# A change to a kernel

A Trainium2 kernel in raw Bass. Each change is traced through the code before it is run; then its result is given, and at the end why.

## The inputs

From the reference program:

~~~python
kernel_name = 'mk_decoder_preln_d2_seqx_r4_d5b6ad'
~~~

The reference program's inputs, by name, type and shape:

~~~text
x: float32 [4, 512, 256]
ctx_512: float32 [4, 1024, 128]
L0_attn_Wq: float32 [256, 256]
L0_attn_bq: float32 [256]
L0_attn_Wk: float32 [256, 256]
L0_attn_bk: float32 [256]
L0_attn_Wv: float32 [256, 256]
L0_attn_bv: float32 [256]
L0_xattn_Wk: float32 [256, 256]
L0_xattn_bk: float32 [256]
L0_xattn_Wq: float32 [256, 256]
L0_xattn_bq: float32 [256]
L0_xattn_Wv: float32 [256, 256]
L0_xattn_bv: float32 [256]
L0_xattn_Wck: float32 [128, 256]
L0_xattn_bck: float32 [256]
L0_xattn_Wcq: float32 [256, 256]
L0_xattn_bcq: float32 [256]
L0_xattn_Wcv: float32 [128, 256]
L0_xattn_bcv: float32 [256]
L0_xattn_Wp: float32 [256, 256]
L0_xattn_bp: float32 [256]
L0_ffn_weight: float32 [256, 256]
L0_ffn_bias: float32 [256]
L1_attn_W_qkv: float32 [256, 768]
L1_attn_b_qkv: float32 [768]
L1_attn_W_out: float32 [256, 256]
L1_attn_b_out: float32 [256]
L1_attn_w_sur: float32 [256]
L1_attn_b_sur: float32 []
L1_attn_threshold: float32 []
L1_xattn_ln1_g: float32 [256]
L1_xattn_ln1_b: float32 [256]
L1_xattn_ln2_g: float32 [256]
L1_xattn_ln2_b: float32 [256]
L1_xattn_a1_wq: float32 [16, 256, 32]
L1_xattn_a1_wk: float32 [16, 256, 32]
L1_xattn_a1_wv: float32 [16, 256, 32]
L1_xattn_a1_li1_w: float32 [512, 256]
L1_xattn_a1_li1_b: float32 [256]
L1_xattn_a1_lnx_g: float32 [256]
L1_xattn_a1_lnx_b: float32 [256]
L1_xattn_a1_lny_g: float32 [256]
L1_xattn_a1_lny_b: float32 [256]
L1_xattn_a1_ln3_g: float32 [256]
L1_xattn_a1_ln3_b: float32 [256]
L1_xattn_a1_li2_w: float32 [256, 1024]
L1_xattn_a1_li2_b: float32 [1024]
L1_xattn_a1_li3_w: float32 [1024, 256]
L1_xattn_a1_li3_b: float32 [256]
L1_xattn_a2_wq: float32 [16, 256, 32]
L1_xattn_a2_wk: float32 [16, 128, 32]
L1_xattn_a2_wv: float32 [16, 128, 32]
L1_xattn_a2_li1_w: float32 [512, 256]
L1_xattn_a2_li1_b: float32 [256]
L1_xattn_a2_lnx_g: float32 [256]
L1_xattn_a2_lnx_b: float32 [256]
L1_xattn_a2_lny_g: float32 [128]
L1_xattn_a2_lny_b: float32 [128]
L1_xattn_a2_ln3_g: float32 [256]
L1_xattn_a2_ln3_b: float32 [256]
L1_xattn_a2_li2_w: float32 [256, 1024]
L1_xattn_a2_li2_b: float32 [1024]
L1_xattn_a2_li3_w: float32 [1024, 256]
L1_xattn_a2_li3_b: float32 [256]
L1_ffn_Wg: float32 [256, 8]
L1_ffn_bg: float32 [8]
L1_ffn_W1: float32 [8, 256, 1024]
L1_ffn_b1: float32 [8, 1024]
L1_ffn_W2: float32 [8, 1024, 256]
L1_ffn_b2: float32 [8, 256]
~~~

## The kernel

This version passes the check below. Parts that the changes do not touch are left out, as marked.

~~~python
from contextlib import ExitStack, contextmanager
import concourse.bass as bass
from concourse import mybir
F32 = mybir.dt.float32
BF16 = mybir.dt.bfloat16
U32 = mybir.dt.uint32
ALU = mybir.AluOpType
ACT = mybir.ActivationFunctionType
AX = mybir.AxisListType
P = 128
B, T, C = 4, 512, 256
TC, CC = 1024, 128
QT, KT, CT = T // P, C // P, TC // P
H, J = 16, 4
HG, W = H // J, 32
D16 = C // H
BANK = 512
EPS = 1e-5
BIG, FAR = 1e30, 2e9
F = 4 * C
FT = F // P
NE = 8
# ... lines 23 to 27 left out
        ctx.enter_context(nc.allow_non_contiguous_dma(reason="bias vectors to columns, once"))
        psum = ctx.enter_context(nc.psum_tensor("psum", [P, 8, BANK], F32))
        x5 = nc.dram_tensor("x_after_layers", [B, P, QT, C], F32, kind="Internal").ap()
        ident = ctx.enter_context(nc.sbuf_tensor("ident", [P, P], F32))
        nhalf = ctx.enter_context(nc.sbuf_tensor("nhalf", [P, QT * QT], F32))
# ... lines 33 to 40 left out
def stage(nc, tag, *names):
    with ExitStack() as s:
        sems = [s.enter_context(nc.semaphore(f"{tag}_{n}")) for n in names]
        with nc.Block() as block:
            yield (block, *sems)
        nums = sorted(x.num for x in sems)
        while nums:
            n = next((i for i, v in enumerate(nums) if v != nums[0] + i), len(nums))
            nc.all_engine_barrier(sems_to_clear=range(nums[0], nums[0] + n))
            nums = nums[n:]
def chained(eng, sem):
    count = [0]
    def then(ins):
        count[0] += 1
        ins.then_inc(sem, 1)
        eng.wait_ge(sem, count[0])
    return then
def norm_stats(nc, tag, src, stats, mv, rstd, eps_var, nhalf, n, sems):
    chain, var_ready, rstd_ready = sems
    def on_vector(dve, then, i=0, src=src, row=None):
# ... lines 61 to 74 left out
    def on_pool(pool, i=0):
        pool.wait_ge(var_ready, i + 1)
        pool.tensor_tensor(rstd[:, 0:n], eps_var[:, 0:n], nhalf[:, 0:n], ALU.pow).then_inc(rstd_ready, 1)
    return on_vector, on_pool
def decoder_layers(nc, es, dram, x5, psum, ident, nhalf, b1c):
    def sb(name, shape, dt=F32):
        return es.enter_context(nc.sbuf_tensor(name, shape, dt))
# ... lines 82 to 101 left out
    rows = sb("rows", [P, 11, C])
    R = {n: rows[:, i, :] for i, n in enumerate(
# ... lines 104 to 107 left out
    Ccol, at, column_of = {}, 0, {}
# ... lines 109 to 131 left out
    stats, mv = sb("stats", [P, CT, 6]), sb("mv", [P, CT, 2])
    eps_var, rstd = sb("eps_var", [P, CT]), sb("rstd", [P, CT])
# ... lines 134 to 137 left out
    V = vbig[:, 0:QT * H * W].rearrange("p (k n) -> p k n", k=QT)
# ... lines 139 to 265 left out
        then(dve.tensor_reduce(amax, s3, AX.X, ALU.max, apply_absolute_value=True))
# ... lines 267 to 286 left out
        def _(dve):
            then = chained(dve, dc)
            then(dve.tensor_tensor(colB[:, 0, :], colB[:, 0, :], colB[:, 1, :], ALU.add))
            quantise(dve, then, xa[:, 0:KT, :], KT, xo[:, 0:KT, :], xh[:, 0:KT, :],
                     work[:, 0:KT * C].rearrange("p (t n) -> p t n", t=KT), amax[:, 0:16], scale[:, 0:16], rscale[:, 0:16])
            dve.sem_inc(quant, 1)
        @block.tensor
        def _(pe):
            pe.transpose(psum[:, KT, 0:n_cols], vectors, ident[0:n_cols, 0:n_cols])
            pe.transpose(psum[:, KT + 1, 0:NE * FT], expert_biases, ident[0:NE * FT, 0:NE * FT])
            pe.wait_ge(quant, 1)
            for n in range(KT):
                for k in range(KT):
                    last = pe.transpose(psum[:, k, n * P:(n + 1) * P], xa[:, n, k * P:(k + 1) * P], ident[:, :])
            last.then_inc(turned, 1)
        @block.scalar
        def _(act):
            act.wait_ge(turned, 1)
            act.copy(wC[:, :, :], psum[:, 0:KT, 0:C])
            act.copy(cols[:, 0:n_cols], psum[:, KT, 0:n_cols])
            act.copy(b1c[:, :, :].rearrange("p e f -> p (e f)"), psum[:, KT + 1, 0:NE * FT])
    def keep_running(pe, times, bank, at=3 * P):
        for _ in range(times):
# ... lines 310 to 313 left out
        jobs, before, loading = first or ((), None, None)
# ... lines 315 to 322 left out
                def _(sp):
                    loading(sp)
            @block.gpsimd
            def _(pool):
                if before is not None:
                    before(pool, chained(pool, pc))
                    pool.sem_inc(prepared, 1)
                for i in range(len(passes)):
                    on_pool(pool, i)
# ... lines 332 to 406 left out
    def products(tag, jobs, before=None, start_wait=None, storing=None):
        on = {"act": [j for j in jobs if j[0] == "act"], "dve": [j for j in jobs if j[0] == "dve"]}
# ... lines 409 to 415 left out
            def _(pe):
                if start_wait is not None:
                    pe.wait_ge(*start_wait)
                for i, (_e, pairs, n, _f) in enumerate(jobs):
                    if i >= 8:
                        e, count = place[i - 8]
                        pe.wait_ge(free[e], count)
                    for k, (lhsT, rhs) in enumerate(pairs):
                        last = pe.matmul(psum[:, i % 8, 0:n], lhsT, rhs, start=(k == 0),
                                         stop=(k == len(pairs) - 1))
                    last.then_inc(summed, 1)
# ... lines 427 to 432 left out
            def _(act):
                evacuate(act, "act")
            @block.vector
            def _(dve):
                if before is not None:
                    dve.wait_ge(prepared, 1)
                evacuate(dve, "dve")
            @block.gpsimd
            def _(pool):
                if before is not None:
                    before(pool, chained(pool, pc))
                    pool.sem_inc(prepared, 1)
            if storing is not None:
                @block.sync
                def _(sp):
                    for t in range(QT):
                        sp.wait_ge(dve_free, t + 1)
                        storing(sp, t).then_inc(stored, 16)
                    sp.wait_ge(stored, 16 * QT)
# ... lines 452 to 474 left out
        at = turn_at[0] + 1 + 4
# ... lines 476 to 486 left out
        kts, halves, scale = n_keys // P, n_keys // BANK, W ** -0.5
        order = list(range(kts))[::-1] if anti else list(range(kts))
# ... lines 489 to 511 left out
        for i, (kind, g, u) in enumerate(events):
# ... lines 513 to 523 left out
        before = list(range(n_before))
        early, during = spread_events(turn_at, kts)
        in_a_quad, since, asked = 3 if terms is None else 2, 0, 0
        then_event = []
        for kind, _g, _h in jobs[len(first):]:
# ... lines 529 to 534 left out
        at = nm * W // 2
        found, at = scr[:, at:at + 2 * nm], at + 2 * nm
# ... lines 537 to 793 left out
    def narrow_heads(tag, q, k, v, V, n_keys, QTg, KTg, MQ, MK, causal=False, add=None):
        (wq, bq, srcQ), (wk, bk, srcK), wv = q, k, v
        kts, halves, scale = n_keys // P, n_keys // BANK, D16 ** -0.5
# ... lines 797 to 814 left out
        for i, (kind, g, u) in enumerate(events):
# ... lines 816 to 822 left out
        before = list(range(n_before))
        early, during = spread_events(turn_at, kts)
        in_a_quad, since, asked = 3, 0, 0
        then_event = []
        for kind, _g, _h in jobs[len(first):]:
# ... lines 828 to 854 left out
        with stage(nc, tag, "projected", "taken", "split_by_pool", "stored", "placed_a", "placed_b", "measured", "freed",
# ... lines 856 to 879 left out
            def _(pe):
# ... lines 881 to 901 left out
                def event(i):
# ... lines 903 to 912 left out
                    if kind == "quad":
# ... lines 914 to 919 left out
                        for j in range(J):
                            r = W * j
                            last = pe.matmul(psum[:, 4 + j, 0:n], QTg[r:r + W, g, t * P:(t + 1) * P],
                                             KTg[r:r + W, g, h * BANK:h * BANK + n], start=not causal, stop=True,
                                             skip_group_check=True)
# ... lines 925 to 932 left out
                    pe.matmul(ring(i)[:, 0:n], MQ[0:ROWS, g % 2, j, t * P:(t + 1) * P],
                              MK[0:ROWS, g % 2, j, h * BANK:h * BANK + n], start=not causal, stop=True,
                              skip_group_check=True).then_inc(measured, 1)
# ... lines 936 to 1022 left out
            def _(pool):
# ... lines 1024 to 1030 left out
                if causal:
                    for n, (g, kt) in enumerate(steps):
                        for p in range(2):
# ... lines 1034 to 1036 left out
                            pool.affine_select(d, d, [[0, 2], [1, P]], ALU.is_ge, 0.0, base=0,
                                               channel_multiplier=-1).then_inc(masked, 1)
# ... lines 1039 to 1100 left out
    def divide(dve, then, g, spread_in, divided, g0=0, add=None):
# ... lines 1102 to 1111 left out
    e.Ccol, e.R, e.ROWS, e.V, e.Vc, e.add_rows, e.amax = \
        Ccol, R, ROWS, V, Vc, add_rows, amax
    e.whole_heads, e.stack, e.colQK, e.nhalf, e.minus_one = whole_heads, stack, colQK, nhalf, minus_one
# ... lines 1115 to 1117 left out
    e.dram, e.hT, e.ident, e.into_rows, e.load_qkv = \
# ... lines 1119 to 1121 left out
    e.mv, e.eps_var, e.rstd = mv, eps_var, rstd
# ... lines 1123 to 1126 left out
    e.parts2, e.prob, e.products, e.psum,  e.quantise, e.stats, e.hide_below = \
# ... lines 1128 to 1136 left out
    e.w_li2, e.w_li3, e.w_sur, e.work, e.x, e.x5, e.xT = \
# ... lines 1138 to 1140 left out
    with nc.Fori(0, B, hint_back_edge=True) as b:
# ... lines 1142 to 1144 left out
        def _(sp):
            sp.wait_ge(slot_loaded[0], 48)
            sp.wait_ge(rows_in, 32)
def batch(e, b):
    nc, dram, psum, R, Ccol, ident = e.nc, e.dram, e.psum, e.R, e.Ccol, e.ident
    x, xh, xa, xo, xT, yT2, yT = e.x, e.xh, e.xa, e.xo, e.xT, e.yT2, e.yT
    one = bass.ds(b, 1)
# ... lines 1152 to 1174 left out
    x5 = e.x5[one].rearrange("o p t c -> p (o t) c")
# ... lines 1176 to 1181 left out
def twice_normed(e, first, gain, turns):
    nc, psum, ident, x, xh, xa = e.nc, e.psum, e.ident, e.x, e.xh, e.xa
    stats, mv, eps_var, rstd = e.stats, e.mv, e.eps_var, e.rstd
# ... lines 1185 to 1187 left out
    with stage(nc, "Do", "prepared", "joined", "added", "dc", "var_ready", "rstd_ready", "normed", "turned") as (
# ... lines 1189 to 1205 left out
        def _(act):
            for h in range(2):
                act.wait_ge(turned, h + 1)
                for target, g, b_ in turns:
                    for k in range(KT):
                        act.activation(target[:, k, h * N:(h + 1) * N], psum[:, h, k * N:(k + 1) * N], ACT.Identity,
                                       bias=b_[:, k:k + 1], scale=g[:, k:k + 1])
        @block.gpsimd
        def _(pool):
            for t in range(QT):
                pool.tensor_tensor(x[:, t, :], x[:, t, :], row, ALU.add).then_inc(prepared, 1)
            for h in range(2):
                s = slice(2 * h, 2 * h + 2)
                for i in range(2):
                    pool.wait_ge(var_ready, 2 * h + i + 1)
                    pool.tensor_tensor(rstd[:, s], eps_var[:, s], e.nhalf[:, 0:2], ALU.pow).then_inc(rstd_ready, 1)
        @block.vector
        def _(dve):
# ... lines 1224 to 1250 left out
            def normalise(h):
                dve.wait_ge(rstd_ready, 2 * h + 2)
                for t in HALVES[h]:
                    dve.tensor_scalar(xh[:, t, :], xa[:, t, :], mv[:, t, 0:1], rstd[:, t:t + 1],
                                      ALU.subtract, ALU.mult).then_inc(normed, 1)
# ... lines 1256 to 1265 left out
def mlp_unit(e, i, target, storing=None, then_norms=None, following=None):
    nc, psum, ident, R, Ccol = e.nc, e.psum, e.ident, e.R, e.Ccol
    a = f"L1_xattn_a{i}_"
    w_li1, xo, xa, xh, xT, hT, yT = e.w_li1[i - 1], e.xo, e.xa, e.xh, e.xT, e.hT, e.yT
    stats, mv, eps_var, rstd = e.stats, e.mv, e.eps_var, e.rstd
# ... lines 1271 to 1284 left out
    with stage(nc, f"u{i}", "prepared", "joined", "added", "dc", "var_ready", "rstd_ready", "normed", "turned", "xT_in",
# ... lines 1286 to 1308 left out
        def _(pe):
# ... lines 1310 to 1316 left out
            def turn(h, round_, bank):
                pe.wait_ge(normed, QT * round_ + 2 * h + 2)
                for k in range(KT):
                    for t in HALVES[h]:
                        c = k * N + t % 2 * P
                        last = pe.transpose(psum[:, bank, c:c + P], xh[:, t, k * P:(k + 1) * P], ident[:, :])
                last.then_inc(turned, 1)
# ... lines 1324 to 1417 left out
        def _(dve):
# ... lines 1419 to 1431 left out
            def normalise(n, h, src):
                dve.wait_ge(rstd_ready, n)
                for t in HALVES[h]:
                    dve.tensor_scalar(xh[:, t, :], src[:, t, :], mv[:, t, 0:1], rstd[:, t:t + 1],
                                      ALU.subtract, ALU.mult).then_inc(normed, 1)
# ... lines 1437 to 1475 left out
def beginning(e, affine):
    nc, psum, ident, x, xh, xT = e.nc, e.psum, e.ident, e.x, e.xh, e.xT
# ... lines 1478 to 1481 left out
    stats = e.scr[:, 0:6 * QT].rearrange("p (t s) -> p t s", s=6)
    mv = e.scr[:, 32:32 + 2 * QT].rearrange("p (t s) -> p t s", s=2)
    eps_var, rstd = e.scr[:, 48:48 + QT], e.scr[:, 64:64 + QT]
    parts = [(t, n0, n) for t in range(QT) for n0, n in ((0, 2 * C), (2 * C, C))]
    with stage(nc, "front", "dc", "var_ready", "rstd_ready", "normed", "turned", "xT_in", "summed", "taken",
# ... lines 1487 to 1518 left out
        def _(act):
            act.wait_ge(raw_turned, 1)
            act.copy(cT.rearrange("p k (a n) -> p (k a) n", n=BANK), psum[:, 6:8, :]).then_inc(raw_in, 1)
            for h in range(2):
                act.wait_ge(turned, h + 1)
                act.copy(xT[:, :, h * N:(h + 1) * N], psum[:, h, :].rearrange("p (k n) -> p k n", k=KT)).then_inc(xT_in, 1)
            act.wait_ge(cn_turned, 1)
            act.activation(cnT.rearrange("p k (a n) -> p (k a) n", n=BANK), psum[:, 6:8, :], ACT.Identity,
                           bias=affine[1][:, 0:1], scale=affine[0][:, 0:1])
        @block.gpsimd
        def _(pool):
            for h in range(2):
                s = slice(2 * h, 2 * h + 2)
                pool.wait_ge(var_ready, h + 1)
                pool.tensor_tensor(rstd[:, s], eps_var[:, s], e.nhalf[:, 0:2], ALU.pow).then_inc(rstd_ready, 1)
            pool.wait_ge(var_ready, 3)
            pool.tensor_tensor(e.rstd[:, 0:CT], e.eps_var[:, 0:CT], e.nhalf[:, 0:CT], ALU.pow).then_inc(rstd_ready, 1)
        @block.vector
        def _(dve):
            then = chained(dve, dc)
            def variance(h):
# ... lines 1540 to 1546 left out
                dve.tensor_scalar(eps_var[:, s], mv[:, s, 1], EPS, None, ALU.add).then_inc(var_ready, 1)
            def normalise(h):
                dve.wait_ge(rstd_ready, h + 1)
                for t in HALVES[h]:
                    dve.tensor_scalar(xh[:, t, :], x[:, t, :], mv[:, t, 0:1], rstd[:, t:t + 1],
                                      ALU.subtract, ALU.mult).then_inc(normed, 1)
# ... lines 1553 to 1556 left out
            def normalise_context(t):
                if t == 0:
                    dve.wait_ge(rstd_ready, 3)
                dve.tensor_scalar(cn[:, t, :], context[:, t, :], e.mv[:, t, 0:1], e.rstd[:, t:t + 1],
                                  ALU.subtract, ALU.mult).then_inc(cn_made, 1)
# ... lines 1562 to 1572 left out
            dve.tensor_scalar(e.eps_var[:, 0:CT], e.mv[:, 0:CT, 1], EPS, None, ALU.add).then_inc(var_ready, 1)
# ... lines 1574 to 1579 left out
def landmark_attention(e):
    nc, psum, x, ident = e.nc, e.psum, e.x, e.ident
# ... lines 1582 to 1591 left out
    with stage(nc, "Asm", "maxed", "exped", "dc", "soft", "turned", "copied", "lm", "lm_in", "k2",
# ... lines 1593 to 1597 left out
        def _(sp):
            e.load_kv(sp)
# ... lines 1600 to 1627 left out
        def _(act):
            act.wait_ge(maxed, 1)
            for t in range(QT):
                for i in range(2):
                    c = 2 * t + i
                    act.activation(half(t, i), half(t, i), ACT.Exp, bias=mxq[:, c:c + 1],
                                   accum_out=sums[:, c:c + 1]).then_inc(exped, 1)
            act.wait_ge(turned, 1)
            act.copy(qkT, psum[:, 0:4, :]).then_inc(copied, 1)
            act.wait_ge(k2, 1)
            act.copy(k1T, psum[0:L, 6, 0:T]).then_inc(k1_in, 1)
        @block.tensor
        def _(pe):
# ... lines 1641 to 1655 left out
            pe.wait_ge(copied, 1)
# ... lines 1657 to 1684 left out
def fp6_linear(e, first):
    nc, psum, x, xh = e.nc, e.psum, e.x, e.xh
# ... lines 1687 to 1691 left out
    with stage(nc, "Cq", "dc", "quant", "turned", "projected", "taken") as (
            block, dc, quant, turned, projected, taken):
        @block.sync
        def _(sp):
            sp.wait_ge(taken, 2 * HG)
            sp.dma_start(e.a2_keys, e.work[:, 4096:8192]).then_inc(e.a2_stored, 16)
            sp.wait_ge(taken, len(jobs))
            sp.dma_start(e.a2_values, e.work[:, 0:4096]).then_inc(e.a2_stored, 16)
        @block.vector
        def _(dve):
            then = chained(dve, dc)
            e.quantise(dve, then, xh[:, :, :], QT, *sc, e.amax, e.scale, e.rscale)
            dve.sem_inc(quant, 1)
# ... lines 1705 to 1723 left out
        def _(act):
            for i, (kind, g, h) in enumerate(jobs):
                act.wait_ge(projected, i + 1)
                bank = psum[:, 2 + i % 4, :]
                if kind == "v":
                    act.copy(values[:, g, :], bank).then_inc(taken, 1)
                    continue
                act.copy(keys[:, g, h * BANK:(h + 1) * BANK], bank).then_inc(taken, 1)
            act.wait_ge(turned, 1)
            act.copy(e.xT[:, :, :], psum[:, 0:KT, :])
    return e.into_rows(x, x, e.xT, e.wC), e.add_rows(x, e.R["L0_ffn_bias"]), None
def hyperbolic_attention(e, first):
    nc, psum, x, V, ident, xo, xT = e.nc, e.psum, e.x, e.V, e.ident, e.xo, e.xT
# ... lines 1737 to 1747 left out
    with stage(nc, "De", "qk_summed", "v_summed", "raw_in", "squared", "zeros", "dc", "imp_in", "least", "rooted", "exped",
# ... lines 1749 to 1777 left out
        def _(dve):
# ... lines 1779 to 1821 left out
            dve.wait_ge(zeros, 2)
# ... lines 1823 to 1852 left out
        def _(sp):
            e.load_qkv(sp, 1)
        @block.gpsimd
        def _(pool):
            pool.wait_ge(e.a2_stored, 16 * 2)
            for i in range(2):
                pool.memset(wide[i][:, :, :, D16:W], 0.0).then_inc(zeros, 1)
            pool.memset(V[:, :, :].rearrange("p t (h w) -> p (t h) w", w=W)[:, :, D16:W], 1.0)
            pool.wait_ge(mapped, 1)
            pool.wait_ge(zeros, 2)
# ... lines 1863 to 1874 left out
    NU = len(units)
# ... lines 1876 to 1892 left out
    with stage(nc, "Da", "scored", "over", "wready", "wready_pool", "logged", "rooted", "summed", "far", "squared", "negated", "exped", "masked", "turned",
# ... lines 1894 to 1897 left out
        def _(pe):
            def score(q):
# ... lines 1900 to 1903 left out
                for j in range(J):
                    pe.matmul(psum[:, j, t * P:n], e.identb[:, :], e.hide_below[:, :], start=True, stop=False,
                              skip_group_check=True)
                for j in range(J):
                    r = W * j
                    last = pe.matmul(psum[:, j, 0:n], QS[r:r + W, g, t * P:n], KS[r:r + W, g, 0:n], start=False, stop=True,
                                     skip_group_check=True)
                last.then_inc(scored, 1)
            def turn(i):
                _q, g, t, j0, nj = units[i]
                pe.wait_ge(masked, i + 1)
                if i:
                    pe.wait_ge(copied_a, i)
                    pe.wait_ge(copied_b, two_banks[i - 1])
                for b in range(block_of(i)):
                    last = pe.transpose(psum[:, 4 + b // 4, (b % 4) * P:(b % 4 + 1) * P],
                                        weight[i % SLOTS][:, b * P:(b + 1) * P], ident[:, :])
                last.then_inc(turned, 1)
            def weigh(i):
# ... lines 1923 to 1927 left out
                for k in range(t + 1):
                    for jj in range(nj):
                        b, r = jj * (t + 1) + k, W * (j0 + jj)
                        last = pe.matmul(psum[r:r + W, 6 + g % 2, t * P:(t + 1) * P], V[:, k, g * P + r:g * P + r + W],
                                         turned_w[i % 2][:, b * P:(b + 1) * P], start=(k == 0), stop=(k == t),
                                         skip_group_check=True)
# ... lines 1934 to 2003 left out
        def _(act):
            act.preload_act_table_set("natural_log_exp_and_others")
            def log_of_square(i):
# ... lines 2007 to 2011 left out
                act.activation(w_, w_, ACT.Ln, bias=e.minus_one[:, :]).then_inc(logged, 1)
            def root(i):
                act.wait_ge(logged, i + 1)
# ... lines 2015 to 2029 left out
            def copy_second(i):
# ... lines 2031 to 2036 left out
                act.copy(turned_w[i % 2][:, T:n], psum[:, 5, 0:n - T]).then_inc(copied_b, 1)
# ... lines 2038 to 2049 left out
        def _(pool):
# ... lines 2051 to 2064 left out
            def cut(i):
# ... lines 2066 to 2068 left out
                pool.affine_select(d, d, [[0, nj], [-1, P]], ALU.is_ge, 0.0, base=0,
                                   channel_multiplier=1).then_inc(masked, 1)
# ... lines 2071 to 2076 left out
                if 0 <= i - 2 < NU:
                    cut(i - 2)
    jobs = []
    for t in range(QT):
        pairs = [(e.yT[:, g, t * P:(t + 1) * P], e.wDo[:, g, :]) for g in range(HG)]
        def f(eng, bank, t=t):
            return eng.scalar_tensor_tensor(x[:, t, :], bank, spike[:, t:t + 1], x[:, t, :], ALU.mult, ALU.add)
        jobs.append((pairs, f))
    return jobs, e.R["L1_attn_b_out"], None
NTL, TL = B * T * 2 // 256 + NE - 1, 256
def mixture(nc, es, dram, x5, out, psum, ident, nhalf, b1c):
# ... lines 2088 to 2103 stand in the diff
    combT = sb("combT", [NE, NT * P])
    lg, ex, top = sb("lg", [P, NT, NE]), sb("ex", [P, NT, NE]), sb("top", [P, NT, NE])
    idx, idf = sb("idx", [P, NT, NE], U32), sb("idf", [P, NT, NE])
    iota, hot = sb("iota", [P, NE]), sb("hot", [P, 2, NT, NE])
    chosen = sb("chosen", [P, NE, NT])
    before_me, all_ones = sb("before_me", [P, P]), sb("all_ones", [P, P])
    restart, totals, running = sb("restart", [P, NE, NT]), sb("totals", [P, NE, NT]), sb("running", [P, NE, NT])
    place, picked = sb("place", [P, NE, NT]), sb("picked", [P, NT, NE])
    count_u, counted = sb("count_u", [P, 24], U32), sb("counted", [P, 24])
    full, tiles_of = sb("full", [P, NE, NE]), sb("tiles_of", [P, 3, NE])
    due, sched_f, sched = sb("due", [P, 24, NE]), sb("sched_f", [P, 24]), sb("sched", [P, 24], U32)
    pos_f, pos = sb("pos_f", [P, 2, NT]), sb("pos", [P, 2, NT], U32)
# ... lines 2116 to 2201 stand in the diff
        def _(dve):
            then = chained(dve, dc)
            wide = [P, NT, NE]
            mxr, sm_ = col[:, 0, :], col[:, 1, :]
            then(dve.tensor_reduce(mxr, lg[:, :, :], AX.X, ALU.max))
            dve.tensor_tensor(lg[:, :, :], lg[:, :, :], mxr.unsqueeze(2).to_broadcast(wide), ALU.subtract).then_inc(ready, 1)
            dve.wait_ge(exped, 1)
            then(dve.tensor_reduce(sm_, ex[:, :, :], AX.X, ALU.add))
            then(dve.reciprocal(sm_, sm_))
            then(dve.tensor_tensor(ex[:, :, :], ex[:, :, :], sm_.unsqueeze(2).to_broadcast(wide), ALU.mult))
            for t in range(NT):
                ins = dve.max(top[:, t, :], ex[:, t, :])
            then(ins)
            for t in range(NT):
                ins = dve.max_index(idx[:, t, :], top[:, t, :], ex[:, t, :])
            then(ins)
            then(dve.tensor_copy(idf[:, :, :], idx[:, :, :]))
            for i in range(2):
                ins = dve.tensor_tensor(hot[:, i, :, :], iota[:, :].unsqueeze(1).to_broadcast(wide),
                                        idf[:, :, i].unsqueeze(2).to_broadcast(wide), ALU.is_equal)
            then(ins)
            dve.tensor_tensor(chosen[:, :, :].rearrange("p e t -> p t e"), hot[:, 0, :, :], hot[:, 1, :, :],
                              ALU.max).then_inc(mixed, 1)
            then(dve.tensor_tensor(mxr, top[:, :, 0], top[:, :, 1], ALU.add))
# ... lines 2226 to 2231 stand in the diff
            dve.tensor_tensor(comb[:, :, :], comb[:, :, :], picked[:, :, :], ALU.add).then_inc(mixed, 1)
            dve.wait_ge(ranked, 1)
            flat = lambda v: v.rearrange("p e t -> p (e t)")
            then(dve.tensor_copy(flat(totals[:, :, :]), psum[:, 7, 0:NE * NT]))
            then(dve.tensor_tensor_scan(flat(running[:, :, :]), flat(restart[:, :, :]), flat(totals[:, :, :]), 0.0,
                                        ALU.mult, ALU.add))
            square = [P, NE, NE]
            then(dve.tensor_scalar(idf[:, 0, :], iota[:, :], float(TL), None, ALU.mult))
            then(dve.tensor_tensor(full[:, :, :], running[:, :, NT - 1].unsqueeze(2).to_broadcast(square),
                                   idf[:, 0, :].unsqueeze(1).to_broadcast(square), ALU.is_gt))
            then(dve.tensor_reduce(tiles_of[:, 0, :], full[:, :, :], AX.X, ALU.add))
# ... lines 2243 to 2258 left out
            dve.tensor_copy(pos[:, :, :], pos_f[:, :, :]).then_inc(placed, 1)
            for t in range(NT):
                dve.wait_ge(biased, t + 1)
                dve.tensor_tensor(xs[:, t, :], psum[:, 4 + t % 2, 0:C], xs[:, t, :], ALU.add).then_inc(crow, 1)
        @block.scalar
        def _(act):
            act.wait_ge(ready, 1)
            act.activation(ex[:, :, :], lg[:, :, :], ACT.Exp).then_inc(exped, 1)
            for i in range(4):
                act.wait_ge(turned, i + 1)
                act.copy(combT[:, i * T:(i + 1) * T], psum[0:NE, i, :]).then_inc(exped, 1)
        @block.tensor
        def _(pe):
# ... lines 2272 to 2281 left out
            for t in range(NT):
                pe.wait_ge(exped, 2 + t // QT)
                if t >= 2:
                    pe.wait_ge(crow, t - 1)
                pe.matmul(psum[:, 4 + t % 2, 0:C], combT[:, t * P:(t + 1) * P], b2s[:, :], start=True,
                          stop=True).then_inc(biased, 1)
        @block.gpsimd
        def _(pool):
            pool.wait_ge(placed, 1)
            pool.wait_ge(cleared, n_cleared)
# ... lines 2292 to 2301 stand in the diff
                e_ = sp.value_load(sched[0:1, t:t + 1], min_val=0, max_val=NE - 1)
                one = bass.ds(e_, 1)
                sp.dma_start(w1[:, t % WS, :, :], dram["L1_ffn_W1"][one].rearrange("o (k p) n -> p (o k) n", p=P)).then_inc(w_in[t % WS], 16)
# ... lines 2305 to 2327 stand in the diff
                pe.wait_ge(x_in[t % XS], 16 * (t // XS + 1))
                if t >= 2:
                    pe.wait_ge(turned_in, t - 1)
                for k in range(KT):
                    for a in range(halves):
                        last = pe.transpose(psum[:, 6 + t % 2, k * TL + a * P:k * TL + (a + 1) * P],
                                            xg[:, t % XS, a, k * P:(k + 1) * P], ident[:, :])
                last.then_inc(turned, 1)
            def rise(t):
                pe.wait_ge(turned_in, t + 1)
                pe.wait_ge(w_in[t % WS], 32 * (t // WS + 1))
                for f in range(FT):
                    m = t * FT // 2 + f // 2
                    if m >= 4 and f % 2 == 0:
                        pe.wait_ge(acted, m - 3)
                    for k in range(KT):
                        last = pe.matmul(psum[:, m % 4, (f % 2) * TL:(f % 2 + 1) * TL], w1[:, t % WS, k, f * P:(f + 1) * P],
                                         xgT[:, t % 2, k, :], start=(f % 2 == 0 and k == 0), stop=(k == KT - 1),
                                         skip_group_check=True)
                    if f % 2:
                        last.then_inc(up, 1)
            def fall(t):
                pe.wait_ge(acted, (t + 1) * FT // 2)
                for a in range(halves):
                    if t >= 1:
                        pe.wait_ge(yready, (t - 1) * halves + a + 1)
# ... lines 2354 to 2356 left out
                    last.then_inc(down, 1)
# ... lines 2358 to 2365 left out
        def _(act):
            for t in range(NTL):
                e_ = act.value_load(sched[0:1, t:t + 1], min_val=0, max_val=NE - 1)
                for f in range(FT):
                    m = t * FT // 2 + f // 2
                    if f % 2 == 0:
                        act.wait_ge(up, m + 1)
                        if f == 0 and t >= 2:
                            act.wait_ge(down, halves * (t - 1))
                    bias = b1c[:, bass.ds(e_, 1), f:f + 1].rearrange("p a b -> p (a b)")
                    ins = act.activation(hid[:, t % 2, f, :], psum[:, m % 4, (f % 2) * TL:(f % 2 + 1) * TL],
# ... lines 2377 to 2382 stand in the diff
                dve.wait_ge(turned, t + 1)
                if t >= 2:
                    dve.wait_ge(up, FT // 2 * (t - 1))
                dve.tensor_copy(xgT[:, t % 2, :, :].rearrange("p k n -> p (k n)"), psum[:, 6 + t % 2, :]).then_inc(turned_in, 1)
            take_rows(0)
            for t in range(NTL):
                if t + 1 < NTL:
                    take_rows(t + 1)
# ... lines 2391 to 2426 stand in the diff
    import concourse.bacc as _bacc
    from concourse.bass_utils import run_bass_kernel_spmd as _run
    nc = _bacc.Bacc("TRN2", target_bir_lowering=False, num_devices=1)
    arrays, dram = {}, {}
    for name, a in inputs.items():
        a = _np.ascontiguousarray(a)
        if name in SCALARS:
            a = a.reshape(1)
        arrays[f"in_{name}"] = a
        dram[name] = nc.dram_tensor(f"in_{name}", a.shape, mybir.dt.from_np(a.dtype), kind="ExternalInput").ap()
    out = nc.dram_tensor("out_0", (B, T, C), F32, kind="ExternalOutput").ap()
# ... lines 2438 to 2440 left out
~~~

## The check

Each version is built for the chip and then run in the instruction-level simulator with its race detector on. The run must end, and the outputs must be finite and agree with the reference within bounds. A version can fail by a data race, a semaphore race, a deadlock, NaN or inf, wrong values, a read of memory that it has not written, or a refusal by the build. The simulator fills memory that was never written with NaN and refuses most reads of bytes that still belong to an earlier tile.

## Change 1, to the kernel above

~~~diff
--- before.py
+++ after.py
@@ -2088,16 +2088,16 @@
     def sb(name, shape, dt=F32):
         return es.enter_context(nc.sbuf_tensor(name, shape, dt))
     NT = B * QT
-    WS, XS, GS = 3, 3, 8
-    x_sorted = nc.dram_tensor("x_by_expert", [NTL * TL, C], F32, kind="Internal").ap()
-    y_sorted = nc.dram_tensor("y_by_expert", [NTL * TL, C], F32, kind="Internal").ap()
-    xs, xn = sb("xs", [P, NT, C]), sb("xn", [P, NT, C])
+    WS, XS = 3, 4
+    ROW, HALF = C + 2, NTL * TL // P // 2
+    x_sorted = nc.dram_tensor("x_by_expert", [NTL * TL, ROW], F32, kind="Internal").ap()
+    y_rows = nc.dram_tensor("y_by_row", [2 * NT * P + NTL * TL, C], F32, kind="Internal").ap()
+    xs, xn = sb("xs", [P, NT, C]), [sb(f"xn{i}", [P, NT, ROW]) for i in range(2)]
     xTall = sb("xTall", [P, KT, NT * P])
     hid = sb("hid", [P, 2, FT, TL])
     w1, w2 = sb("ew1", [P, WS, KT, F]), sb("ew2", [P, WS, FT, C])
-    xg, xgT = sb("xg", [P, XS, TL // P, C]), sb("xgT", [P, 2, KT, TL])
+    xg, xgT = sb("xg", [P, XS, TL // P, ROW]), sb("xgT", [P, 2, KT, TL])
     yg = sb("yg", [P, 2, TL // P, C])
-    got = sb("got", [P, GS, C])
     b2s = sb("b2s", [NE, C])
     wg, bg = sb("wg", [P, KT, NE]), sb("bg", [P, NE])
     comb = sb("comb", [P, NT, NE])
@@ -2116,86 +2116,117 @@
     col = sb("col", [P, 4, NT])
     stats, mv = sb("mstats", [P, NT, 6]), sb("mmv", [P, NT, 2])
     eps_var, rstd = sb("mev", [P, NT]), sb("mrstd", [P, NT])
+    flat_w1 = w1[:, :, :, :].rearrange("p s k n -> p (s k n)")
+    blank = flat_w1[:, 0:HALF * ROW].rearrange("p (r n) -> p r n", n=ROW)
+    back = (xTall[:, :, :].rearrange("p k n -> p (k n)").rearrange("p (t c) -> p t c", c=C),
+            flat_w1[:, 0:NT * C].rearrange("p (t c) -> p t c", c=C))
     w_in = [es.enter_context(nc.semaphore(f"expert_weights_in{i}")) for i in range(WS)]
     x_in = [es.enter_context(nc.semaphore(f"expert_rows_in{i}")) for i in range(XS)]
     y_out = [es.enter_context(nc.semaphore(f"expert_rows_out{i}")) for i in range(2)]
+    batch_in = [es.enter_context(nc.semaphore(f"batch_in{b}")) for b in range(B)]
+    both_back = [es.enter_context(nc.semaphore(f"both_back{b}")) for b in range(B)]
     cleared = es.enter_context(nc.semaphore("sorted_cleared"))
     sent = es.enter_context(nc.semaphore("rows_sorted"))
-    with stage(nc, "mi", "in_", "zeroed") as (block, in_, zeroed):
+    with stage(nc, "mn", "in_", "ones_in", "blank_in", "counts_in", "dc", "var_ready", "rstd_ready", "normed", "turned", "copied",
+               "gated") as (
+            block, in_, ones_in, blank_in, counts_in, dc, var_ready, rstd_ready, normed, turned, copied, gated):
         @block.sync
         def _(sp):
-            sp.dma_start(xs[:, :, :].rearrange("p (b t) c -> p b t c", b=B), x5.rearrange("b p t c -> p b t c")).then_inc(in_, 16)
+            for b in range(B):
+                sp.dma_start(xs[:, b * QT:(b + 1) * QT, :], x5[b]).then_inc(batch_in[b], 16)
             sp.dma_start(wg[:, :, :], dram["L1_ffn_Wg"].rearrange("(k p) n -> p k n", p=P)).then_inc(in_, 16)
             sp.dma_start(bg[:, :], dram["L1_ffn_bg"].partition_broadcast(P)).then_inc(in_, 16)
             sp.dma_start(b2s[:, :], dram["L1_ffn_b2"]).then_inc(in_, 16)
-            sp.wait_ge(in_, 16 * 4)
+            sp.wait_ge(in_, 16 * 3)
+        def number_blanks(pool, i):
+            pool.iota(blank[:, :, C + 1].bitcast(U32), [[1, HALF]], base=2 * NT * P + i * P * HALF,
+                      channel_multiplier=HALF).then_inc(blank_in, 1)
+        @block.gpsimd
+        def _(pool):
+            pool.memset(blank[:, :, 0:C + 1], 0.0)
+            number_blanks(pool, 0)
+            pool.iota(idx[:, 0, :], [[1, NE]], base=0, channel_multiplier=0)
+            pool.iota(count_u[:, :], [[1, 24]], base=0, channel_multiplier=0).then_inc(counts_in, 1)
+            for b in range(B):
+                pool.wait_ge(var_ready, b + 1)
+                tiles = slice(b * QT, (b + 1) * QT)
+                pool.tensor_tensor(rstd[:, tiles], eps_var[:, tiles], nhalf[:, tiles], ALU.pow).then_inc(rstd_ready, 1)
+            pool.wait_ge(cleared, 16)
+            number_blanks(pool, 1)
+            pool.wait_ge(ones_in, 1)
+            pool.affine_select(before_me[:, :], before_me[:, :], [[1, P]], ALU.is_gt, 0.0, base=0,
+                               channel_multiplier=-1)
+            for i in range(2):
+                pool.iota(xn[i][:, :, C + 1].bitcast(U32), [[P, NT]], base=i * NT * P, channel_multiplier=1)
         @block.vector
         def _(dve):
-            dve.memset(hid[:, :, :, :], 0.0).then_inc(zeroed, 1)
-            dve.memset(before_me[:, :], 1.0).then_inc(zeroed, 1)
+            then = chained(dve, dc)
+            def measure(b):
+                dve.wait_ge(batch_in[b], 16)
+                for t in range(b * QT, (b + 1) * QT):
+                    last = dve.bn_stats(stats[:, t, :], xs[:, t, :])
+                then(last)
+                for t in range(b * QT, (b + 1) * QT):
+                    last = dve.bn_aggr(mv[:, t, :], stats[:, t, :])
+                then(last)
+                tiles = slice(b * QT, (b + 1) * QT)
+                dve.tensor_scalar(eps_var[:, tiles], mv[:, tiles, 1], EPS, None, ALU.add).then_inc(var_ready, 1)
+            def normalise(b):
+                dve.wait_ge(rstd_ready, b + 1)
+                for t in range(b * QT, (b + 1) * QT):
+                    dve.tensor_scalar(xn[0][:, t, 0:C], xs[:, t, :], mv[:, t, 0:1], rstd[:, t:t + 1],
+                                      ALU.subtract, ALU.mult).then_inc(normed, 1)
+            dve.memset(before_me[:, :], 1.0).then_inc(ones_in, 1)
             dve.memset(all_ones[:, :], 1.0)
             dve.memset(restart[:, :, 1:NT], 1.0)
             dve.memset(restart[:, :, 0:1], 0.0)
+            measure(0)
+            for b in range(B):
+                if b + 1 < B:
+                    measure(b + 1)
+                normalise(b)
+            dve.wait_ge(counts_in, 1)
+            dve.tensor_copy(iota[:, :], idx[:, 0, :])
+            dve.tensor_copy(counted[:, :], count_u[:, :])
+            dve.wait_ge(in_, 16 * 3)
+            dve.wait_ge(gated, 1)
+            dve.tensor_tensor(lg[:, :, :], psum[:, 6, 0:NT * NE].rearrange("p (t e) -> p t e", e=NE),
+                              bg[:, :].unsqueeze(1).to_broadcast([P, NT, NE]), ALU.add)
+        @block.tensor
+        def _(pe):
+            def turn(b):
+                if b >= 2:
+                    pe.wait_ge(copied, b - 1)
+                pe.wait_ge(normed, QT * (b + 1))
+                for t in range(QT):
+                    for k in range(KT):
+                        last = pe.transpose(psum[:, 2 * (b % 2) + k, t * P:(t + 1) * P],
+                                            xn[0][:, b * QT + t, k * P:(k + 1) * P], ident[:, :])
+                last.then_inc(turned, 1)
+            turn(0)
+            pe.wait_ge(in_, 16 * 3)
+            for b in range(B):
+                if b + 1 < B:
+                    turn(b + 1)
+                pe.wait_ge(copied, b + 1)
+                for tt in range(b * QT, (b + 1) * QT):
+                    for k in range(KT):
+                        last = pe.matmul(psum[:, 6, tt * NE:(tt + 1) * NE], xTall[:, k, tt * P:(tt + 1) * P], wg[:, k, :],
+                                         start=(tt == 0 and k == 0), stop=(k == KT - 1), skip_group_check=True)
+            last.then_inc(gated, 1)
         @block.scalar
         def _(act):
-            act.wait_ge(zeroed, 1)
-            zeros = hid[:, :, :, :].rearrange("p s f n -> p (s f n)")
-            rows = x_sorted.rearrange("(p r) c -> p (r c)", p=P)
-            at = 0
-            while at < NTL * TL * C // P:
-                n = min(2 * FT * TL, NTL * TL * C // P - at)
-                act.dma_start(rows[:, at:at + n], zeros[:, 0:n]).then_inc(cleared, 16)
-                at += n
-        @block.gpsimd
-        def _(pool):
-            pool.iota(idx[:, 0, :], [[1, NE]], base=0, channel_multiplier=0)
-            pool.iota(count_u[:, :], [[1, 24]], base=0, channel_multiplier=0)
-            pool.wait_ge(zeroed, 2)
-            pool.affine_select(before_me[:, :], before_me[:, :], [[1, P]], ALU.is_gt, 0.0, base=0,
-                               channel_multiplier=-1)
-    n_cleared = 16 * -(-(NTL * TL * C // P) // (2 * FT * TL))
-    with stage(nc, "mn", "dc", "var_ready", "rstd_ready", "normed", "turned", "copied", "gated", "logged") as (
-            block, dc, var_ready, rstd_ready, normed, turned, copied, gated, logged):
-        on_vector, on_pool = norm_stats(nc, "mn", xs, stats, mv, rstd, eps_var, nhalf, NT, (dc, var_ready, rstd_ready))
-        @block.gpsimd
-        def _(pool):
-            on_pool(pool)
-        @block.vector
-        def _(dve):
-            then = chained(dve, dc)
-            dve.tensor_copy(iota[:, :], idx[:, 0, :])
-            dve.tensor_copy(counted[:, :], count_u[:, :])
-            on_vector(dve, then)
-            for t in range(NT):
-                dve.tensor_scalar(xn[:, t, :], xs[:, t, :], mv[:, t, 0:1], rstd[:, t:t + 1],
-                                  ALU.subtract, ALU.mult).then_inc(normed, 1)
-            for t in range(NT):
-                dve.wait_ge(gated, t + 1)
-                dve.tensor_tensor(lg[:, t, :], psum[:, 6, t * NE:(t + 1) * NE], bg[:, :], ALU.add)
-        @block.tensor
-        def _(pe):
-            for b in range(B):
-                if b >= 2:
-                    pe.wait_ge(copied, b - 1)
-                for t in range(QT):
-                    tt = b * QT + t
-                    pe.wait_ge(normed, tt + 1)
-                    for k in range(KT):
-                        last = pe.transpose(psum[:, 2 * (b % 2) + k, t * P:(t + 1) * P],
-                                            xn[:, tt, k * P:(k + 1) * P], ident[:, :])
-                last.then_inc(turned, 1)
-            for tt in range(NT):
-                pe.wait_ge(copied, tt // QT + 1)
-                for k in range(KT):
-                    last = pe.matmul(psum[:, 6, tt * NE:(tt + 1) * NE], xTall[:, k, tt * P:(tt + 1) * P], wg[:, k, :],
-                                     start=(tt == 0 and k == 0), stop=(k == KT - 1), skip_group_check=True)
-                if tt == NT - 1:
-                    last.then_inc(gated, NT)
-        @block.scalar
-        def _(act):
+            sorted_rows = x_sorted.rearrange("(p i r) c -> p i (r c)", p=P, i=2)
+            def clear_half(i):
+                act.wait_ge(blank_in, i + 1)
+                act.dma_start(sorted_rows[:, i, :], blank.rearrange("p r n -> p (r n)")).then_inc(cleared, 16)
+            clear_half(0)
             for b in range(B):
                 act.wait_ge(turned, b + 1)
                 act.copy(xTall[:, :, b * T:(b + 1) * T], psum[:, 2 * (b % 2):2 * (b % 2) + 2, :]).then_inc(copied, 1)
+                act.copy(xn[1][:, b * QT:(b + 1) * QT, 0:C], xn[0][:, b * QT:(b + 1) * QT, 0:C])
+            clear_half(1)
+    n_cleared = 32
     with stage(nc, "mg", "dc", "ready", "exped", "mixed", "turned", "crow", "biased", "ranked", "placed") as (
             block, dc, ready, exped, mixed, turned, crow, biased, ranked, placed):
         @block.vector
@@ -2226,6 +2257,7 @@
             then(dve.tensor_scalar(mxr, mxr, 1e-8, None, ALU.add))
             then(dve.reciprocal(mxr, mxr))
             for i in range(2):
+                dve.tensor_tensor(xn[i][:, :, C], top[:, :, i], mxr, ALU.mult)
                 then(dve.tensor_tensor(col[:, 2 + i, :], top[:, :, i], mxr, ALU.mult))
                 dst = comb if i == 0 else picked
                 then(dve.tensor_tensor(dst[:, :, :], hot[:, i, :, :], col[:, 2 + i, :].unsqueeze(2).to_broadcast(wide), ALU.mult))
@@ -2292,10 +2324,18 @@
             for t in range(NT):
                 for i in range(2):
                     pool.indirect_dma_start(out=x_sorted[:, :], out_offset=bass.IndirectOffsetOnAxis(
-                        ap=pos[:, i, t:t + 1], axis=0), in_=xn[:, t, :], in_offset=None).then_inc(sent, 16)
-    with stage(nc, "ex", "turned", "turned_in", "up", "acted", "down", "yready") as (
-            block, turned, turned_in, up, acted, down, yready):
+                        ap=pos[:, i, t:t + 1], axis=0), in_=xn[i][:, t, :], in_offset=None).then_inc(sent, 16)
+    with stage(nc, "ex", "turned", "turned_in", "up", "acted", "down", "yready", "added", "stored") as (
+            block, turned, turned_in, up, acted, down, yready, added, stored):
         halves = TL // P
+        def fetch_results(eng, i):
+            for b in range(B):
+                at = i * NT * P + b * T
+                eng.dma_start(back[i][:, b * QT:(b + 1) * QT, :],
+                              y_rows[at:at + T, :].rearrange("(t p) c -> p t c", p=P)).then_inc(both_back[b], 16)
+        def wait_for_results(eng):
+            for i in range(2):
+                eng.wait_ge(y_out[i], 16 * halves * ((NTL + 1 - i) // 2))
         @block.sync
         def _(sp):
             def weights(t):
@@ -2305,23 +2345,33 @@
                 sp.dma_start(w2[:, t % WS, :, :], dram["L1_ffn_W2"][one].rearrange("o (f p) n -> p (o f) n", p=P)).then_inc(w_in[t % WS], 16)
             def rows(t):
                 sp.dma_start(xg[:, t % XS, :, :], x_sorted[t * TL:(t + 1) * TL, :].rearrange("(p a) c -> p a c", a=halves)).then_inc(x_in[t % XS], 16)
-            def results(t):
-                sp.wait_ge(yready, halves * (t + 1))
-                sp.dma_start(y_sorted[t * TL:(t + 1) * TL, :].rearrange("(p a) c -> p a c", a=halves),
-                             yg[:, t % 2, :, :]).then_inc(y_out[t % 2], 16)
             for t in range(WS):
                 weights(t)
             sp.wait_ge(sent, 16 * 2 * NT)
             for t in range(XS):
                 rows(t)
-            for t in range(XS, NTL):
-                sp.wait_ge(turned, t - XS + 1)
-                rows(t)
+            for t in range(WS, NTL):
                 sp.wait_ge(down, halves * (t - WS + 1))
                 weights(t)
-                results(t - WS)
-            for t in range(NTL - WS, NTL):
-                results(t)
+                if t >= XS:
+                    sp.wait_ge(turned, t - XS + 1)
+                    sp.wait_ge(y_out[t % 2], 16 * halves * ((t - XS) // 2 + 1))
+                    rows(t)
+            wait_for_results(sp)
+            fetch_results(sp, 0)
+            ov = out.rearrange("b (t p) c -> b p t c", p=P)
+            for b in range(B):
+                sp.wait_ge(added, 2 * (b + 1))
+                sp.dma_start(ov[b], xs[:, b * QT:(b + 1) * QT, :]).then_inc(stored, 16)
+            sp.wait_ge(stored, 16 * B)
+        @block.gpsimd
+        def _(pool):
+            for t in range(NTL):
+                for a in range(halves):
+                    pool.wait_ge(yready, halves * t + a + 1)
+                    pool.indirect_dma_start(out=y_rows[:, :], out_offset=bass.IndirectOffsetOnAxis(
+                        ap=xg[:, t % XS, a, C + 1:C + 2].bitcast(U32), axis=0), in_=yg[:, t % 2, a, :],
+                        in_offset=None).then_inc(y_out[t % 2], 16)
         @block.tensor
         def _(pe):
             def turn(t):
@@ -2377,6 +2427,8 @@
                                          ACT.Gelu_apprx_tanh, bias=bias)
                     if f % 2:
                         ins.then_inc(acted, 1)
+            wait_for_results(act)
+            fetch_results(act, 1)
         @block.vector
         def _(dve):
             def take_rows(t):
@@ -2391,36 +2443,15 @@
                 for a in range(halves):
                     dve.wait_ge(down, halves * t + a + 1)
                     if t >= 2 and a == 0:
-                        dve.wait_ge(y_out[t % 2], 16 * (t // 2))
-                    dve.tensor_copy(yg[:, t % 2, a, :], psum[:, 4 + a, 0:C]).then_inc(yready, 1)
-    gathered = [es.enter_context(nc.semaphore(f"row_back{i}")) for i in range(GS)]
-    with stage(nc, "mo", "added", "stored") as (block, added, stored):
-        pairs = [(t, i) for t in range(NT) for i in range(2)]
-        @block.gpsimd
-        def _(pool):
-            for i in range(2):
-                pool.wait_ge(y_out[i], 16 * ((NTL + 1 - i) // 2))
-            for n, (t, i) in enumerate(pairs):
-                if n >= GS:
-                    pool.wait_ge(added, n - GS + 1)
-                pool.indirect_dma_start(out=got[:, n % GS, :], out_offset=None, in_=y_sorted[:, :],
-                                        in_offset=bass.IndirectOffsetOnAxis(ap=pos[:, i, t:t + 1], axis=0)).then_inc(
-                                            gathered[n % GS], 16)
-        @block.vector
-        def _(dve):
-            for n, (t, i) in enumerate(pairs):
-                dve.wait_ge(gathered[n % GS], 16 * (n // GS + 1))
-                if i:
-                    dve.wait_ge(added, n)
-                dve.scalar_tensor_tensor(xs[:, t, :], got[:, n % GS, :], col[:, 2 + i, t:t + 1], xs[:, t, :],
-                                         ALU.mult, ALU.add).then_inc(added, 1)
-        @block.sync
-        def _(sp):
-            ov = out.rearrange("b (t p) c -> p (b t) c", p=P)
-            for t in range(NT):
-                sp.wait_ge(added, 2 * (t + 1))
-                sp.dma_start(ov[:, t, :], xs[:, t, :]).then_inc(stored, 16)
-            sp.wait_ge(stored, 16 * NT)
+                        dve.wait_ge(y_out[t % 2], 16 * halves * (t // 2))
+                    dve.tensor_scalar(yg[:, t % 2, a, :], psum[:, 4 + a, 0:C], xg[:, t % XS, a, C:C + 1], None,
+                                      ALU.mult).then_inc(yready, 1)
+            for b in range(B):
+                dve.wait_ge(both_back[b], 32)
+                mine = xs[:, b * QT:(b + 1) * QT, :]
+                for i in range(2):
+                    dve.tensor_tensor(mine, mine, back[i][:, b * QT:(b + 1) * QT, :], ALU.add).then_inc(added, 1)
+                    dve.wait_ge(added, 2 * b + i + 1)
 SCALARS = ("L1_attn_b_sur", "L1_attn_threshold")
 def kernel(**inputs):
     import numpy as _np
~~~

### Trace

1. The hunks in order.
 - Allocation: `XS` 3→4, `got` gone, `ROW = C + 2`, `x_sorted` widened, `y_rows` new, `xn` becomes two tensors, `xg` widened.
 - Views and semaphores: `flat_w1`, `blank` and `back` alias `w1` and `xTall`; `batch_in` and `both_back` are new.
 - Stages "mi" and "mn" merge: loads, norms, transposes (banks 0-3), gate (bank 6), clearing of `x_sorted`.
 - "mg": `xn[i][:, :, C]` takes the gate weight; scatter sends `xn[i]`.
 - "ex": result scatter by pool, reload into `back`, row prefetch guarded by `y_out`, final adds and stores. Stage "mo" is removed.

2. Sizes. `NTL` = 4·512·2/256 + 7 = 23; `HALF` = 23·256/128/2 = 23; `ROW` = 258. `blank` needs 23·258 = 5934 elements of `w1`'s 3·2·1024 = 6144. `back[1]` needs 16·256 = 4096; `back[0]` needs 4096 of `xTall`'s 2·2048 = 4096. All fit. Per partition, `xn` grows 16640 bytes, `xg` grows 2112 and `got` returns 8192: net +10560. The large tensors of `mixture` come to about 157 KB, with the small ones near 172 KB, against the roughly 208 KiB that the Trainium skill (SBUF) gives as usable. The outer residents that are printed are small.

3. Are all bytes of `x_sorted` written? `"(p i r) c -> p i (r c)"` gives 128·2·23 = 5888 = 23·256 rows. Pool memsets columns 0..256, then `number_blanks(pool, 0)` writes column 257 and raises `blank_in`. Each Q7 core serves its own partitions in FIFO order, so the iota's completion on all cores covers the memset. `act.wait_ge(blank_in, 1)` precedes the first DMA. Both halves together cover every row.

4. Can the second numbering overwrite column 257 while the first DMA reads it? `pool.wait_ge(cleared, 16)` needs the full 16 of the sole issued DMA, since the second is held by `blank_in` ≥ 2. So no foreign increment can meet the wait. Act reaches `clear_half(1)` after its four batches; pool reaches the numbering after four `rstd` steps, which need only vector. No cycle. In "mg", `pool.wait_ge(cleared, n_cleared)` with 32 precedes the row scatters, and `sent` plus the stage barrier precede `weights(0)` into `w1`.

5. Norms. Vector runs measure(0), measure(1), normalise(0), and so on. `measure(b)` waits for `batch_in[b]` at 16, one DMA per semaphore. `var_ready` b+1 is met by pool's turn b, and `normalise(b)` waits for `rstd_ready` b+1. `nhalf` has 16 columns, so `nhalf[:, 12:16]` is valid. The last normalise raises `normed` to 16, which turn(3) requires.

6. PE. turn(0) uses banks 0-1 and turn(1) banks 2-3; turn(2) waits for `copied` 1 before reusing banks 0-1, and turn(3) waits for 2. The gate matmuls for b wait for `copied` b+1. Only the first has `start`, which clears bank 6's bits once; later disjoint columns overwrite on k=0 and add on k=1. Transposes use other banks. The nested `turn` has its own `last`, so `gated` hangs on the final matmul. Vector reads bank 6 after it.

7. Who fills `xn`? Columns 0..255 of `xn[0]` come from vector; act copies them to `xn[1]` after `turned` b+1, which follows `normed`. Column 257 is iota, `i*2048 + 128*t + p`, with bytes disjoint from the other writers. Column 256 is written in "mg", after `then(dve.reciprocal(mxr, mxr))`; pool's scatter waits for `placed`, raised later on vector's FIFO queue. All 258 columns exist before the scatter. As float32 the numbers are finite subnormal patterns, only moved by DMA; transposes read columns up to 255.

8. Vector also reads `iota` and `counted` sources after `counts_in`; pool's mask select waits for `ones_in`. `wg` and `bg` readers wait for all 48 of `in_`. The removed `zeroed` and `hid` clearing leave `hid` unwritten until the activation writes it.

9. Prefetch in "ex". For t=3: `down` ≥ 2, weights(3), no rows because 0..3 were preloaded. For t=4: `down` ≥ 4, weights(4), `turned` ≥ 1, `y_out[0]` ≥ 32, then slot 0. Tile 0's two scatters are exactly 32. For t=10: `y_out[0]` ≥ 32·4, tiles 0, 2, 4, 6. For t=22: ≥ 32·10, tiles 0..18, where 18 is the slot's owner. Can tile t−2's increments meet this early? Vector waits for `y_out[t % 2]` ≥ 32·(t//2) before writing the next `yg` of that parity, so its scatters are not yet issued. The count is exact, and protects both the index column and vector's weight read of `xg`.

10. Does this wait hang? `down` 2(t−2) means tile t−3 fell, which needed vector's `yready` for tile t−4; pool then scatters without needing sync. Rows through t−1 are already loaded, leaving two tiles of lookahead beyond t−3. Left-out PE ordering lines cannot be checked.

11. Result scatter. `xg[:, t % XS, a, C:C + 1]` is a [P, 1] float32 scalar beside one PSUM tensor, legal on vector; the output is SBUF. Its load is ordered through `x_in`, PE and `down`. Pool waits for `yready` 2t+a+1, and uses the U32 index at column 257. Real rows lie in 0..4095, unique per (i, t, p); blanks start at 4096 and end at 9983, inside 4096 + 5888 = 9984 rows. No destination repeats, so unordered scatters do not overlap. Blanks carry weight 0.

12. Reload. `wait_for_results` asks 32·12 = 384 for even tiles and 32·11 = 352 for odd tiles, all scatters. `fetch_results` reads row i·2048 + b·512 + t·128 + p, matching the iota. `back[1]` overlays `w1` slots 0-1: all matmuls have finished, through `down`, `yready` and `y_out`, before act issues. `back[0]` overlays `xTall`, last read in "mn".

13. `both_back[b]` gets 16 from each of two queues; `dve.wait_ge(both_back[b], 32)` requires both in full, so a partial mixture cannot satisfy it. The two adds are separated by `added` waits at 2b+1 and 2b+2; sync stores batch b at 2(b+1), layout `"b (t p) c -> b p t c"` matching `xs`. The weight formerly applied by `col` in "mo" is now applied once, to `yg`.

14. Forecast. The riskiest new access is the refill of an `xg` slot while a scatter may read its index column; `sp.wait_ge(y_out[t % 2], 16 * halves * ((t - XS) // 2 + 1))` closes it. The remaining doubt is how the builder treats the strided bitcast views. No traced step fails, so a pass is expected.

Verdict before the run: it passes the check (chance of passing: 83 in 100).

### Result

The version passed the check.

## Why change 1 passed

A near version failed with a data race:

~~~text
RaceCondition: Single-core race (core 0)
WRITE(y_by_row) without proper synchronization with prior op WRITE(y_by_row) that updates expert_rows_out0 to 80, but this WRITE only waited on expert_rows_out0 >= 64 since its last clear or decrement (16 increments before that are not counted). Both are SDMA packets (numbered per (queue, engine) ring, over the whole run, in the order their producers registered them): prior is packet #40 on SWDGE queue 0 (qPoolDynamic) engine 10; current is packet #41 on SWDGE queue 0 (qPoolDynamic) engine 7: different SDMA engines of one queue, and nothing but a waited semaphore orders packets across engines. [cut]
[cut]
~~~

From that version to this one:

~~~diff
--- before.py
+++ after.py
@@ -2092,5 +2092,5 @@
     ROW, HALF = C + 2, NTL * TL // P // 2
     x_sorted = nc.dram_tensor("x_by_expert", [NTL * TL, ROW], F32, kind="Internal").ap()
-    y_rows = nc.dram_tensor("y_by_row", [2 * NT * P + P * HALF, C], F32, kind="Internal").ap()
+    y_rows = nc.dram_tensor("y_by_row", [2 * NT * P + NTL * TL, C], F32, kind="Internal").ap()
     xs, xn = sb("xs", [P, NT, C]), [sb(f"xn{i}", [P, NT, ROW]) for i in range(2)]
     xTall = sb("xTall", [P, KT, NT * P])
@@ -2139,8 +2139,11 @@
             sp.dma_start(b2s[:, :], dram["L1_ffn_b2"]).then_inc(in_, 16)
             sp.wait_ge(in_, 16 * 3)
+        def number_blanks(pool, i):
+            pool.iota(blank[:, :, C + 1].bitcast(U32), [[1, HALF]], base=2 * NT * P + i * P * HALF,
+                      channel_multiplier=HALF).then_inc(blank_in, 1)
         @block.gpsimd
         def _(pool):
             pool.memset(blank[:, :, 0:C + 1], 0.0)
-            pool.iota(blank[:, :, C + 1].bitcast(U32), [[1, HALF]], base=2 * NT * P, channel_multiplier=HALF).then_inc(blank_in, 1)
+            number_blanks(pool, 0)
             pool.iota(idx[:, 0, :], [[1, NE]], base=0, channel_multiplier=0)
             pool.iota(count_u[:, :], [[1, 24]], base=0, channel_multiplier=0).then_inc(counts_in, 1)
@@ -2149,4 +2152,6 @@
                 tiles = slice(b * QT, (b + 1) * QT)
                 pool.tensor_tensor(rstd[:, tiles], eps_var[:, tiles], nhalf[:, tiles], ALU.pow).then_inc(rstd_ready, 1)
+            pool.wait_ge(cleared, 16)
+            number_blanks(pool, 1)
             pool.wait_ge(ones_in, 1)
             pool.affine_select(before_me[:, :], before_me[:, :], [[1, P]], ALU.is_gt, 0.0, base=0,
@@ -2212,12 +2217,14 @@
         @block.scalar
         def _(act):
-            act.wait_ge(blank_in, 1)
             sorted_rows = x_sorted.rearrange("(p i r) c -> p i (r c)", p=P, i=2)
-            for i in range(2):
+            def clear_half(i):
+                act.wait_ge(blank_in, i + 1)
                 act.dma_start(sorted_rows[:, i, :], blank.rearrange("p r n -> p (r n)")).then_inc(cleared, 16)
+            clear_half(0)
             for b in range(B):
                 act.wait_ge(turned, b + 1)
                 act.copy(xTall[:, :, b * T:(b + 1) * T], psum[:, 2 * (b % 2):2 * (b % 2) + 2, :]).then_inc(copied, 1)
                 act.copy(xn[1][:, b * QT:(b + 1) * QT, 0:C], xn[0][:, b * QT:(b + 1) * QT, 0:C])
+            clear_half(1)
     n_cleared = 32
     with stage(nc, "mg", "dc", "ready", "exped", "mixed", "turned", "crow", "biased", "ranked", "placed") as (
~~~

The riskiest place is the blank rows' scatter numbers. Pool issues each result scatter once `yready` allows it, with no wait on the first's `y_out` increment between a tile's two, so no row of one may share a destination in `y_rows` with a row of the other.

`blank` is sent twice into `x_sorted`, once per half. The near version numbered it once, with `base=2 * NT * P`, so row (p, r) carried 4096 + 23·p + r in both halves. Their `x_sorted` rows, 46·p + r and 46·p + 23 + r, differ by 23. That is odd, so they lie in opposite `a` and can fall in one tile.

The message fits: `expert_rows_out0` reaches 80 with tile 4's first scatter (32 + 32 + 16). The later write had waited only for 64, what vector's `y_out` wait demands for tile 4. The pair is likely tile 4's two scatters; the message names no tile.

`number_blanks(pool, i)` adds `i * P * HALF` = 2944, giving 4096 to 7039 and 7040 to 9983, inside the 9984 rows. `pool.wait_ge(cleared, 16)` keeps the renumbering off the first DMA's source; `act.wait_ge(blank_in, i + 1)` holds the second.

The rule comes from the message and the DMA skill page: one queue does not order DMA writes across engines; a waited semaphore does.

On a chip. No chip run of this version is shown, and a pass in the simulator leaves that open.

The trace in hindsight. Step 11 decided it: "No destination repeats, so unordered scatters do not overlap". That is true, but the step gives only the blanks' end points, 4096 and 9983; it never shows that the two halves get different bases, which is what the near version lacked. Step 4 correctly closed the renumbering against the first DMA. Step 14 ranks the `xg` refill as riskiest, while the near run broke at the blank numbers.

One figure is off. Step 2: "with the small ones near 172 KB"; the printed `mixture` tensors sum to 167,968 bytes, about 168 KB. The verdict does not move.

One clause is false. Step 4 says that `sent` precedes `weights(0)`; sync calls `weights(t)` before `sp.wait_ge(sent, 16 * 2 * NT)`. What keeps that load off `blank` is pool's `cleared` wait in "mg" and the stage barrier after it, so the conclusion stands.

Step 10 rested partly on left-out PE lines. The result settles its hang question, step 2's space and step 14's doubt about the bitcast views, for the builder and simulator.

To carry over. When scatters that nothing orders take their row numbers from a block copied more than once, check that each copy gets its own range of numbers, padding rows included, and that renumbering the block waits for the DMA still reading it.
